# A change to a kernel

A Trainium2 kernel in raw Bass. Each change is traced through the code before it is run; then its result is given, and at the end why.

## The inputs

From the reference program:

~~~python
kernel_name = 'mk_conv_attn_hybrid_d2_conv_nchw512_r4_289ad9'
~~~

The reference program's inputs, by name, type and shape:

~~~text
x: float32 [16, 128, 16, 16]
L0_conv_Wq: float32 [16, 128]
L0_conv_bq: float32 [16]
L0_conv_Wk: float32 [16, 128]
L0_conv_bk: float32 [16]
L0_conv_Wv: float32 [128, 128]
L0_conv_bv: float32 [128]
L0_conv_gamma: float32 [1]
L1_attn_Wq: float32 [128, 128]
L1_attn_Wk: float32 [128, 128]
L1_attn_Wv: float32 [128, 128]
L1_attn_Wo: float32 [128, 128]
L1_ffn_router_w: float32 [128, 8]
L1_ffn_router_b: float32 [8]
L1_ffn_w1: float32 [8, 128, 256]
L1_ffn_b1: float32 [8, 256]
L1_ffn_wg: float32 [8, 256, 256]
L1_ffn_bg: float32 [8, 256]
L1_ffn_wv: float32 [8, 256, 256]
L1_ffn_bv: float32 [8, 256]
L1_ffn_w2: float32 [8, 256, 128]
L1_ffn_b2: float32 [8, 128]
~~~

## The kernel

This version passes the check below. Parts that the changes do not touch are left out, as marked.

~~~python
from contextlib import ExitStack
import concourse.bass as bass
import numpy as np
from concourse import mybir
F32 = mybir.dt.float32
F32R = mybir.dt.float32r
BF16 = mybir.dt.bfloat16
U32 = mybir.dt.uint32
I32 = mybir.dt.int32
ALU = mybir.AluOpType
ACT = mybir.ActivationFunctionType
AX = mybir.AxisListType
B = 16
C = 128
N = 256
P = 128
TPB = N // P
NT = B * TPB
TOK = B * N
KD = 16
H = 8
HD = 16
E = 8
TOP = 2
FF = 256
# ... lines 26 to 30 left out
QROWS = STACK + 3
LOADS = 6
# ... lines 33 to 50 stand in the diff
    v = items * per
    if isinstance(v, int):
        if cap is not None:
            v = min(v, cap * per)
        if v <= 0:
            return
    eng.wait_ge(sem, v)
def done(eng, sem, images, per=1, extra=0):
# ... lines 59 to 64 left out
def waits_after(eng, met, waits, most=None):
# ... lines 66 to 80 left out
def need_after(eng, met, *waits):
    waits_after(eng, met, waits)
def part(t, a):
    return t[:, a:6 - a:5 - 2 * a, :]
def halves(t):
    return t[:].rearrange("p (a n) -> p a n", a=2)
def live(b):
    return not isinstance(b, int) or 0 <= b < B
def folds(t):
    return isinstance(t, int) and 0 <= t < E
def at_step(t, at):
# ... lines 92 to 99 stand in the diff
    for t in range(FIRST):
        step(t, t % 2)
    with eng.Fori(FIRST, LAST - 1, 2) as i:
        for u in range(2):
# ... lines 104 to 139 stand in the diff
        def sb(name, shape, dt=F32):
            return ctx.enter_context(nc.sbuf_tensor(name, shape, dt))
        def ps(name, shape, dt=F32):
            return ctx.enter_context(nc.psum_tensor(name, shape, dt))
        def sem(name):
# ... lines 145 to 155 stand in the diff
        ones = sb("ones", [P, P], BF16)
        neg_half = sb("neg_half", [P, B])
# ... lines 158 to 165 left out
        xn = [sb(f"xn{p}", [P, N]) for p in range(2)]
        xs = [sb(f"xs{p}", [P, N]) for p in range(2)]
        kvT = [sb(f"kvT{p}", [P, TPB, C + KD]) for p in range(2)]
        qz = [sb(f"qz{p}", [P, N]) for p in range(2)]
        vkz = [sb(f"vkz{p}", [P, C]) for p in range(2)]
        x1 = [sb(f"x1{p}", [P, N]) for p in range(2)]
# ... lines 172 to 177 left out
        tn1 = [sb(f"tn1{p}", [P, TPB, C]) for p in range(2)]
        xnT = [sb(f"xnT{p}", [P, N]) for p in range(2)]
        parts = [sb(f"parts{p}", [P, 6, N], BF16) for p in range(2)]
        rest = [sb(f"rest{p}", [P, 2 * N]) for p in range(2)]
# ... lines 182 to 186 left out
        oT = [sb(f"oT{p}", [P, 16, 32]) for p in range(2)]
        rden = [sb(f"rden{p}", [P, 16]) for p in range(2)]
        onrm = [sb(f"onrm{p}", [P, 16, 32]) for p in range(2)]
# ... lines 190 to 196 left out
        rows = [sb(f"rows{p}", [P, 2, TPB, ROW]) for p in range(2)]
# ... lines 198 to 208 left out
        mask = [sb(f"mask{p}", [P, TPB, E], BF16) for p in range(2)]
        cum = [sb(f"cum{p}", [P, TPB, E], BF16) for p in range(2)]
# ... lines 211 to 220 stand in the diff
        tiles_e = sb("tiles_e", [P, E])
        upto = sb("upto", [P, E, E])
        ends = sb("ends", [P, E])
        te = sb("te", [P, ST])
# ... lines 225 to 234 stand in the diff
        vring = sb("vring", [P, RING, TPB * C])
        prob = sb("prob", [P, H, TPB, N])
        MX = [ps(f"MX{i}", [P, 2, N]) for i in range(2)]
        EX = [ps(f"EX{i}", [P, 2, N]) for i in range(2)]
# ... lines 239 to 246 stand in the diff
            col[name] = cs[:, at:at + n]
            at += n
        gavg, ident, wkv, wq, bkv_b = (col[k] for k in ("gavg", "ident", "wkv", "wq", "bkv"))
# ... lines 250 to 311 stand in the diff
                sp.dma_start(w1s[:], w1_t[bass.ds(e, 1)].rearrange("o (k f) d -> f (o k) d", f=P)
                             ).then_inc(s["fold_ld"], 16)
                for n, w in enumerate((wg, wv)):
# ... lines 315 to 325 stand in the diff
                if live(b):
                    ring = b % RING if isinstance(b, int) else sp.snap(b % RING)
                    done(sp, s["mT_ok"], b + 1)
                    for part in range(3):
                        d = qst[STACK + part:STACK + part + 1, bass.ds(ring, 1), :]
                        sp.dma_start(d.rearrange("p o (r t) -> p (o r) t", t=P),
# ... lines 332 to 334 left out
                if live(b):
# ... lines 336 to 339 left out
                    for dst, runs in ((qst, ((0, 3), (0, 2), (0, 1))), (kst, ((3, 6), (4, 6), (5, 6)))):
                        row = 0
# ... lines 342 to 355 left out
            steps(sp, step, B + 5)
            pad_slots(sp, range(E // 2), "pad_st")
            sp.wait_ge(s["vk_mm"], B)
            sp.wait_ge(s["pad_st"], 16 * (E // 2 + 1))
            sp.wait_ge(s["pad2_st"], 16 * (E // 2))
# ... lines 361 to 381 stand in the diff
                sp.dma_start(out[2 * g:2 * g + 2].rearrange("b c n -> c b n"),
                             fin[2 * g // (B // 2)][:, b:b + 2, :]).then_inc(s["out_st"], 16)
            sp.wait_ge(s["out_st"], 16 * B // 2)
        @block.gpsimd
        def _(pool):
            for p in range(2):
                pool.memset(vaug[p][:], 0.0).then_inc(s["z_pool"], 1)
            pool.wait_ge(s["z_pool"], 2)
            for p in range(2):
                pool.memset(vaug[p][:, :, :, HD:HD + 1], 1.0).then_inc(s["z_pool"], 1)
            pool.memset(neg_half[:], -0.5).then_inc(s["z_pool"], 1)
            pool.wait_ge(s["z_pool"], 5)
            pool.memset(kst[STACK:P, :, :], 1.0).then_inc(s["z_pool"], 1)
            pool.wait_ge(s["z_pool"], 6)
            pool.memset(ones[:], 1.0).then_inc(s["ones_ok"], 1)
            def group_roots(lo, hi, again):
                pool.wait_ge(s["g_eps"], again + 1)
                pool.tensor_tensor(grstd[:, lo:hi], gvar[:, lo:hi], neg_half[:, lo:hi],
# ... lines 400 to 422 stand in the diff
                for k in range(TPB):
                    pool.indirect_dma_start(
                        out=slots, out_offset=bass.IndirectOffsetOnAxis(ap=dest[q][:, n, k:k + 1], axis=0),
                        in_=rows[q][:, n, k, :], in_offset=None).then_inc(s[f"row_st{q}"], 16)
            def step(t, p):
# ... lines 428 to 466 left out
            def root(b, q, nm, ve, rs, nb, nm_ok, ve_ok, rs_ok, nb_ok, used):
                done(pool, s[used], b - 1, TPB)
                done(pool, s[ve_ok], b + 1)
                pool.tensor_tensor(rs[q][:], ve[q][:], neg_half[:, 0:TPB], ALU.pow).then_inc(s[rs_ok], 1)
                done(pool, s[nm_ok], b + 1)
# ... lines 472 to 487 stand in the diff
            act.dma_start(cs[:, N_FIRST:], cols[:, N_FIRST:]).then_inc(s["c_ld"], 16)
            def head_exp(b, h):
                done(act, s["ex_mm"], b, H, h + 1)
                done(act, s["pv_mm"], b - 1, 2, h // 4 + 1)
                act.activation(prob[:, h, :, :], EX[h % 2][:], ACT.Exp, scale=SCALE).then_inc(s["ex_ok"], 1)
            def norm_x(b, p):
# ... lines 494 to 496 left out
                act.activation(xn[p][:], pick(X, b), ACT.Identity, scale=grstd[:, bass.ds(b, 1)],
                               bias=gshift[:, bass.ds(b, 1)]).then_inc(s["xn_ok"], 1)
            def norm_plus_x(b, p):
                done(act, s["x1_ok"], b - 1)
                act.activation(xs[p][:], pick(X, b), ACT.Identity, scale=grstd1[:, bass.ds(b, 1)],
                               bias=gshift[:, bass.ds(b, 1)]).then_inc(s["xs_ok"], 1)
# ... lines 503 to 507 left out
            def step(t, p):
# ... lines 509 to 534 left out
                if live(b):
                    done(act, s["qk_mm"], b + 1)
                    done(act, s["parts_st"], b - 1, 16)
                    act.copy(part(parts[q], 0), halves(W[0])).then_inc(s["hi_ok"], 1)
                b, q = t, p
                if live(b):
                    done(act, s["q_mm"], b + 1)
                    act.activation(qz[q][0:KD, :], W[2][0:KD, 0:N], ACT.Identity,
                                   bias=bq_c).then_inc(s["q_ok"], 1)
                b, q = t - 6, p
# ... lines 545 to 551 stand in the diff
                    act.copy(part(parts[q], 1), halves(rest[q])).then_inc(s["mid_ok"], 1)
# ... lines 553 to 560 left out
                if live(b):
                    done(act, s["v_mm"], b + 1)
                    done(act, s["vaug_ok"], b - RING + 1)
                    act.copy(pick(vring, b % RING), W[2][:, 0:N]).then_inc(s["v_ok"], 1)
                b, q = t - 6, p
                if live(b):
                    done(act, s["route"], b, ROUTE, 1)
# ... lines 568 to 575 stand in the diff
                b, q = t, p
                if live(b):
                    done(act, s["t1_mm"], b + 1)
                    act.copy(pick(T, TPB * b, TPB), W[2][:, 0:N]).then_inc(s["T_ok"], 1)
                if e:
                    head_exp(t - 4, 3)
# ... lines 582 to 588 stand in the diff
                    norm_x(t + 1, o)
# ... lines 590 to 596 left out
                if live(b):
                    done(act, s["mT_mm"], b + 1)
                    done(act, s["mrow_ld"], b - 1, 48)
                    act.copy(mrow[q][:], W[2][0:3 * H * TPB, 0:P // 2].bitcast(BF16)).then_inc(s["mT_ok"], 1)
            act.wait_ge(s["f_ld"], 16)
            act.wait_ge(s["c_ld"], 16)
            act.wait_ge(s["g_shift"], 2)
            norm_x(0, 0)
# ... lines 605 to 637 stand in the diff
        @block.vector
        def _(dve):
            for z in (qz[0], qz[1], vkz[0], vkz[1]):
                dve.memset(z[:], 0.0).then_inc(s["z_dve"], 1)
            for z in (cum[1], mask[1]):
                dve.memset(z[:], 0.0).then_inc(s["z_cum"], 1)
# ... lines 644 to 654 left out
                dve.tensor_tensor(gtmp[:, v], gagg[:, v, 0], gagg[:, v, 0], ALU.mult).then_inc(s["g_sq"], 1)
                dve.wait_ge(s["g_sq"], again + 1)
                dve.tensor_tensor(gagg[:, v, 1], gagg[:, v, 1], gtmp[:, v], ALU.add).then_inc(s["g_m2"], 1)
# ... lines 658 to 663 left out
                dve.tensor_tensor(gtmp[:, v], gall[:, v, 0], gall[:, v, 0], ALU.mult).then_inc(s["g_sqm"], 1)
                dve.wait_ge(s["g_sqm"], again + 1)
                dve.tensor_tensor(gvar[:, v], gall[:, v, 1], gtmp[:, v], ALU.subtract).then_inc(s["g_var"], 1)
# ... lines 667 to 685 left out
            def along(v, k):
                return v.rearrange("p (o n) -> p o n", o=1).broadcast_to([P, k, v.shape[1]])
# ... lines 688 to 743 left out
                    dve.tensor_tensor(pickd[q][:, c], onehot[q][:, c], slot[q][:], ALU.mult).then_inc(s["route"], 1)
# ... lines 745 to 770 left out
            def step(t, p):
# ... lines 772 to 845 left out
                if live(b):
                    stats(b, q, st2, ag2, ve2, nm2, "t2_ok", "bn2", "agg2", "ve2_ok", "nm2_ok", "nb2_ok", route)
                if at_step(t, 0):
                    channel_stats(GN_FIRST, B)
                if at_step(t, 1):
# ... lines 851 to 870 stand in the diff
                dve.wait_ge(s["tab"], n_tab[0])
            dve.tensor_tensor(cend[:], cum[1][:, 1], mask[1][:, 1], ALU.add).then_inc(s["cend_ok"], 1)
            dve.wait_ge(s["cnt_mm"], 1)
            dve.wait_ge(s["pv_mm"], 2 * B)
# ... lines 875 to 881 stand in the diff
            tab(dve.tensor_reduce(ends[:], upto[:], AX.X, ALU.add))
            tab(dve.tensor_tensor(past, tile_no.rearrange("p (j o) -> p j o", o=1).broadcast_to([P, ST, E]),
                                  along(ends[:], ST), ALU.is_ge))
            tab(dve.tensor_reduce(te[:], past, AX.X, ALU.add))
# ... lines 886 to 924 stand in the diff
                v = slice(g * (NT // 8), (g + 1) * (NT // 8))
                dve.tensor_tensor(y0[:, v, :], y0[:, v, :], y1[:, v, :], ALU.add).then_inc(s["sum"], 1)
        @block.tensor
        def _(pe):
            def group_means(lo, hi, again):
                pe.wait_ge(s["g_m2"], again + 1)
# ... lines 931 to 972 left out
            def folded(ok, t, per=1):
                need(pe, ok, t if isinstance(t, int) else E, per, E)
            def step(t, p):
# ... lines 976 to 985 left out
                b, q = t, p
# ... lines 987 to 993 stand in the diff
                    mm.then_inc(s["kv_mm"], 1)
                b, q = t - 4, p
                if live(b):
                    done_after(pe, (s["c_ld"], 16), (s["mp2"], b + 1), (s["T_ok"], t), (s["v_ok"], t - 1))
# ... lines 998 to 1030 left out
                if live(b):
# ... lines 1032 to 1035 left out
                    for k in range(TPB):
                        mm = pe.transpose(W[2][:, k * P:(k + 1) * P], rows2[q][:, k, :], ident)
# ... lines 1038 to 1044 left out
                if live(b):
# ... lines 1046 to 1048 left out
                    pe.matmul(W[2][0:KD, 0:N], wq, xn[q][:], start=True, stop=True).then_inc(s["q_mm"], 1)
                b, q = t - 6, p
                if live(b):
# ... lines 1052 to 1058 stand in the diff
                    mm.then_inc(s["rt_mm"], 1)
                maxima(3)
                b, q = t - 1, o
                if live(b):
                    done(pe, s["q_ok"], t + 1)
                    done(pe, s["x2T_ok"], t - 5)
                    for k in range(TPB):
                        mm = pe.matmul(W[2][:, k * C:(k + 1) * C], xnT[q][:, k * P:(k + 1) * P], awv,
# ... lines 1067 to 1079 left out
                if live(b):
# ... lines 1081 to 1083 left out
                    for k in range(TPB):
                        for g in range(2):
                            mm = pe.matmul(W[0][:, k * C:(k + 1) * C], ao[q][:, g, k * P:(k + 1) * P],
# ... lines 1087 to 1091 left out
                if live(b):
                    done(pe, s["x1_ok"], b + 1)
                    done(pe, s["v_ok"], t)
                    for k in range(TPB):
                        mm = pe.transpose(W[2][:, k * P:(k + 1) * P], x1[q][:, k * P:(k + 1) * P], ident)
                    mm.then_inc(s["t1_mm"], 1)
# ... lines 1098 to 1108 stand in the diff
                exps(6, 7)
# ... lines 1110 to 1118 stand in the diff
            pe.wait_ge(s["t2_ok"], B)
# ... lines 1120 to 1167 stand in the diff
                pe.wait_ge(s["sum"], n + 1)
                for k in range(4):
                    mm = pe.matmul(bank[:, k * P:(k + 1) * P], y0[:, 4 * n + k, :], ident, start=False, stop=(k == 3))
                mm.then_inc(s["fin_mm"], 1)
def kernel(**inputs):
# ... lines 1173 to 1175 left out
    tables, pad = constants()
# ... lines 1177 to 1204 left out
~~~

## The check

Each version is built for the chip and then run in the instruction-level simulator with its race detector on. The run must end, and the outputs must be finite and agree with the reference within bounds. A version can fail by a data race, a semaphore race, a deadlock, NaN or inf, wrong values, a read of memory that it has not written, or a refusal by the build. The simulator fills memory that was never written with NaN and refuses most reads of bytes that still belong to an earlier tile.

## Change 1, to the kernel above

~~~diff
--- before.py
+++ after.py
@@ -33,18 +33,21 @@
 PART = 32
 FIRST, LAST = 8, 14
 ROW = C + 2
-SLOTS = TOK + P
-MAXT = TOK // P
-ST = 72
-assert ST >= TOP * TOK // P + E - 1
+PAIR = 2 * P
+SLOTS = TOK + PAIR
+MAXT = TOK // PAIR
+ST = 39
+assert ST >= (TOP * TOK + E * (PAIR - 1)) // PAIR
+LANES = 6
+WORDS = -(-ST // 8)
 ROUTE = 22
 GN_FIRST = 4
-SPARE = ST - TOP * TOK // P
+SPARE = ST - TOP * TOK // PAIR
 PADS = E + SPARE
 FIRST_COLS = (("gavg", P), ("ident", P), ("wkv", C + KD), ("wq", KD), ("bkv", C + KD), ("bq", 1), ("gamma", 1))
 LATER_COLS = (("lower", P), ("awq", C), ("awk", C), ("awv", C), ("awo", 2 * C), ("rw", E), ("rb", E),
-              ("target", 2 * NT), ("prefer", E), ("first_slot", E), ("step128", MAXT), ("upto", E * E),
-              ("tile_no", ST), ("powers", 4))
+              ("target", 2 * NT), ("prefer", E), ("first_slot", E), ("step", MAXT), ("upto", E * E),
+              ("tile_no", ST), ("powers", 8))
 N_FIRST = sum(n for _, n in FIRST_COLS)
 N_COLS = N_FIRST + sum(n for _, n in LATER_COLS)
 def need(eng, sem, items, per=1, cap=None):
@@ -92,8 +95,6 @@
     return isinstance(t, int) and t == at
 def within(j):
     return not isinstance(j, int) or 0 <= j < ST
-def in_lane(i, lane, lanes=4):
-    return (i - lane) * (16 // lanes) + 16
 def pick(t, i, n=1):
     return t[:, bass.ds(i, n), :].rearrange("p a n -> p (a n)")
 def steps(eng, step, last):
@@ -104,36 +105,25 @@
             step(i + u, u)
     for t in range(LAST, last):
         step(t, t % 2)
-def tiles(eng, tile, after, before=0):
-    for j in range(before, 8):
-        tile(j, j % 8)
-    with eng.Fori(8, ST - 8, 8) as i:
-        for u in range(8):
-            tile(i + u, u)
-    for j in range(ST - 8, ST + after):
-        tile(j, j % 8)
-def tiles_by_four(eng, tile, packed, after, before):
-    experts = [None]
-    def with_experts(j, r):
-        if r % 4 == 0:
-            experts[0] = eng.value_load(packed[0:1, bass.ds(j // 4, 1)], min_val=0, max_val=E ** 8 - 1)
-        tile(j, r % 4, experts[0])
-    tiles(eng, with_experts, after, before)
-def expert_of(experts, r, back=0):
-    return (experts // E ** (4 + r - back)) % E
+def expert_words(eng, packed):
+    return [eng.value_load(packed[0:1, g:g + 1], min_val=0, max_val=E ** 8 - 1) for g in range(WORDS)]
+def expert_of(eng, words, j):
+    return eng.snap((words[j // 8] // E ** (j % 8)) % E)
 def constants():
     row = np.arange(P)
-    pad = np.zeros((PADS, P, ROW), np.float32)
-    pad[:, :, C + 1] = TOP * TOK + np.arange(PADS * P).reshape(PADS, P)
-    tok = row[:, None, None] + P * np.arange(NT)[None, None, :] + TOK * np.arange(TOP)[None, :, None]
+    pad = np.zeros((PADS, PAIR, ROW), np.float32)
+    pad.view(np.uint32)[:, :, C + 1] = TOP * TOK + np.arange(PADS * PAIR).reshape(PADS, PAIR)
+    tok = NT * row[:, None, None] + np.arange(NT)[None, None, :] + TOK * np.arange(TOP)[None, :, None]
     tables = {
         "gavg": np.kron(np.eye(P // 4), np.full((4, 4), 0.25)), "ident": np.eye(P),
         "lower": np.triu(np.ones((P, P)), 1),
-        "target": tok.reshape(P, -1), "prefer": E - np.arange(E), "first_slot": SLOTS * np.arange(E),
-        "step128": P * np.arange(MAXT), "upto": np.tril(np.ones((E, E))).ravel(), "tile_no": np.arange(ST),
-        "powers": E ** np.arange(4),
+        "prefer": E - np.arange(E), "first_slot": SLOTS * np.arange(E),
+        "step": PAIR * np.arange(MAXT), "upto": np.tril(np.ones((E, E))).ravel(), "tile_no": np.arange(ST),
+        "powers": E ** np.arange(8),
     }
-    return {name: v.astype(np.float32) for name, v in tables.items()}, pad
+    tables = {name: v.astype(np.float32) for name, v in tables.items()}
+    tables["target"] = tok.reshape(P, -1).astype(np.uint32).view(np.float32)
+    return tables, pad
 def hybrid_block(nc, x, cols, w1_t, b1, wg, bg, wv, bv2, w2, b2, pad, out):
     ctx = ExitStack()
     with ctx:
@@ -145,11 +135,10 @@
             return ctx.enter_context(nc.semaphore(name))
         X = sb("X", [P, B, N])
         T = sb("T", [P, NT, C])
-        Ah = sb("Ah", [P, E, 2 * FF], F32R)
-        Al = sb("Al", [P, E, 2 * FF], F32R)
-        bias = sb("bias", [P, E, 2 * FF])
+        A = sb("A", [P, E, 2 * FF])
+        bias = sb("bias", [P, E, 4])
         w2s = sb("w2s", [P, E, FF // P, C])
-        b2r = sb("b2r", [P, E, C], BF16)
+        b2s = sb("b2s", [P, E, C])
         cs = sb("cs", [P, N_COLS])
         idb = sb("idb", [P, P], BF16)
         tri = sb("tri", [P, P], BF16)
@@ -211,10 +200,11 @@
         slot = [sb(f"slot{p}", [P, TPB, E]) for p in range(2)]
         pickd = [sb(f"pickd{p}", [P, 2, TPB, E]) for p in range(2)]
         dest = [sb(f"dest{p}", [P, 2, TPB], U32) for p in range(2)]
-        bgv = sb("bgv", [P, 2 * FF])
+        b1c = sb("b1c", [P, E, FF // P])
+        bgvr = sb("bgvr", [4 * E, P])
+        bgvT = sb("bgvT", [P, 4 * E])
         w1s = sb("w1s", [P, FF // P, C])
         wgv = sb("wgv", [P, FF // P, 2 * FF])
-        b1s = sb("b1s", [P, FF // P])
         cend = sb("cend", [P, E], BF16)
         cnt = sb("cnt", [P, E])
         cnt_i = sb("cnt_i", [P, E], I32)
@@ -225,10 +215,9 @@
         tstart = sb("tstart", [P, ST])
         toff = sb("toff", [P, ST])
         toff2 = sb("toff2", [P, ST])
-        te1 = sb("te1", [P, ST])
-        te4 = sb("te4", [P, ST // 4, 4])
-        four = sb("four", [P, ST // 4 + 2])
-        packed = sb("packed", [P, ST // 4 + 1], I32)
+        te1 = sb("te1", [P, WORDS * 8])
+        te8 = sb("te8", [P, WORDS, 8])
+        packed = sb("packed", [P, WORDS], I32)
         table_b = sb("table_b", [P, ST], I32)
         qst = sb("qst", [P, RING, H * N], BF16)
         kst = sb("kst", [P, RING, H * N], BF16)
@@ -239,8 +228,8 @@
         PV = ps("PV", [P, 2, N])
         W = [ps(f"W{i}", [P, 512]) for i in range(3)]
         scr = nc.dram_tensor("qk_parts", (B, 6, P, N), BF16, kind="Internal").ap()
-        slots = nc.dram_tensor("slots", (E * SLOTS + SPARE * P, ROW), F32, kind="Internal").ap()
-        res = nc.dram_tensor("res", (TOP * TOK + PADS * P, C), F32, kind="Internal").ap()
+        slots = nc.dram_tensor("slots", (E * SLOTS + SPARE * PAIR, ROW), F32, kind="Internal").ap()
+        res = nc.dram_tensor("res", (TOP * TOK + PADS * PAIR, C), F32, kind="Internal").ap()
         rows2 = [r[:, 0, :, 0:C] for r in rows]
         at, col = 0, {}
         for name, n in FIRST_COLS + LATER_COLS:
@@ -250,62 +239,65 @@
         bq_c, gamma_c = col["bq"][0:KD], col["gamma"][0:KD]
         awq, awk, awv, rw, rb_b = (col[k] for k in ("awq", "awk", "awv", "rw", "rb"))
         awo = col["awo"].rearrange("p (g c) -> p g c", g=2)
-        tgt = col["target"].rearrange("p (k j) -> p k j", k=2)
+        tgt = col["target"].bitcast(U32).rearrange("p (k j) -> p k j", k=2)
         prefer = col["prefer"]
         first_slot = col["first_slot"]
-        step128 = col["step128"]
+        slot_step = col["step"]
         upto_c = col["upto"]
         tile_no = col["tile_no"]
         powers = col["powers"]
-        xt = [kvT[k % 2][:, k // 2, 0:ROW] for k in range(4)]
-        tag = sb("tag", [P, 8, 2])
-        ttarget = sb("ttarget", [P, 8], U32)
-        xh = [sb(f"xh{p}", [P, P], F32R) for p in range(2)]
-        xl = [sb(f"xl{p}", [P, P], F32R) for p in range(2)]
-        hb = rest
-        sg = xs
-        gt = xn
-        gT = x1
-        ys = [tn1[k % 2][:, k // 2, :] for k in range(4)]
+        bgv = bgvT[:].rearrange("p (n e k) -> p e n k", n=2, e=E)
+        def pair_of_rows(t, flat):
+            return t[:].rearrange(flat)[:, 0:2 * ROW].rearrange("p (k c) -> p k c", c=ROW)
+        xt = ([pair_of_rows(t, "p k n -> p (k n)") for t in kvT] + [pair_of_rows(t, "p a r -> p (a r)") for t in oT]
+              + [pair_of_rows(t, "p a r -> p (a r)") for t in onrm])
+        target = [t[:, :, C + 1:C + 2].bitcast(U32) for t in xt]
+        xT = [sb(f"xT{p}", [P, PAIR]) for p in range(2)]
+        Ae = [sb(f"Ae{p}", [P, 2 * FF]) for p in range(2)]
+        sg = [halves(t) for t in rest]
+        gT = [sb(f"gT{p}", [P, FF // P, PAIR]) for p in range(2)]
+        yb = [sb(f"yb{p}", [P, 2, C]) for p in range(2)]
+        ys = [sb(f"ys{p}", [P, 2, C]) for p in range(4)]
         y0 = X[:].rearrange("p b n -> p (b n)").rearrange("p (t c) -> p t c", c=C)
         spare = prob[:].rearrange("p h k n -> p (h k n)")
         past = spare[:, 0:ST * E].rearrange("p (j e) -> p j e", e=E)
         pastn = spare[:, ST * E:2 * ST * E].rearrange("p (j e) -> p j e", e=E)
         cmp_ = spare[:, 2 * ST * E:2 * ST * E + E * MAXT].rearrange("p (e j) -> p e j", e=E)
-        b2s, b2_rest = spare[:, 0:E * C], spare[:, E * C:2 * E * C]
-        b2_parts = [spare[:, (4 + k) * E * C // 2:(5 + k) * E * C // 2].bitcast(BF16) for k in range(2)]
         y1 = prob[:].rearrange("p h k n -> p (h k n)").rearrange("p (t c) -> p t c", c=C)
         banks = [t[:].rearrange("p a n -> p (a n)") for t in (*MX, *EX)] + [
             PV[:].rearrange("p a n -> p (a n)"), W[0][:], W[1][:], W[2][:]]
+        gate_b = [t[:] for t in EX]
+        val_b = [PV[:], W[0][:].rearrange("p (a n) -> p a n", a=2)]
+        y_b = [W[1 + p][:, 0:2 * C].rearrange("p (k c) -> p k c", c=C) for p in range(2)]
         fin = [t[:].rearrange("p r n -> p (r n)").bitcast(F32)[:, 0:B // 2 * N].rearrange("p (b n) -> p b n", n=N)
                for t in (qst, kst)]
-        names = """x_ld0 x_ld1 x_ld2 x_ld3 f_ld c_ld z_pool z_dve z_four g_bn g_ag g_sq g_m2 g_mm g_all g_sqm g_var
+        names = """x_ld0 x_ld1 x_ld2 x_ld3 f_ld c_ld z_pool z_dve g_bn g_ag g_sq g_m2 g_mm g_all g_sqm g_var
             g_eps g_rstd g_shift idb_ok xn_ok xs_ok kv_mm kv_ok q_mm q_ok vk_mm vk_ok out_mm x1_ok
             t1_mm T_ok bn1 agg1 nm1_ok ve1_ok rs1_ok nb1_ok tn1_ok t2_mm xnT_ok qk_mm hi_ok rest_ok
             mid_ok lo_ok v_mm v_ok vaug_ok parts_st stack_ld mx_mm mx_ok mp0 mr0 mp1 mp2 mT_mm mT_ok
             mrow_ld ex_mm ex_ok pv_mm oT_ok rden_ok onrm_ok ao_ok wo_mm t2_ok bn2 agg2 nm2_ok ve2_ok
-            rs2_ok nb2_ok tn2_ok t3_mm x2T_ok rt_mm lg_ok z_cum z_b2 ones_ok w_ld fold_ld bgv_ld
-            fold_mm Ah_ok Al_ok fbias_mm bias_ok route lexp_ok rank_mm copy_ok tag_ok gate_ok
+            rs2_ok nb2_ok tn2_ok t3_mm x2T_ok rt_mm lg_ok z_cum ones_ok w_ld fold_ld bgv_ld bgvT_mm bgvT_ok
+            fold_mm A_ok fbias_mm bias_ok route lexp_ok rank_mm copy_ok tag_ok gate_ok
             row_st0 row_st1 cend_ok cnt_mm cnt_ok tab tab_ok pad_st pad2_st slot_ld0 slot_ld1
-            slot_ld2 slot_ld3 xT_mm xh_ok xl_ok gv_mm first_ok second_ok sg_ok gt_ok gT_mm gT_ok
-            y_mm ys_ok b2_ok b2_ld res_st0 res_st1 res_st2 res_st3 sum fin_mm fin_ok out_st tags_ok
-            ttarget_ok y_ld0 y_ld1 y_ld2 y_ld3""".split()
+            slot_ld2 slot_ld3 slot_ld4 slot_ld5 xT_mm xT_ok Ae_ok gate_mm val_mm sg_ok gT_ok
+            y_mm yb_ok ys_ok b2_ld res_st0 res_st1 res_st2 res_st3 sum fin_mm fin_ok out_st
+            y_ld0 y_ld1 y_ld2 y_ld3""".split()
         s = {n: sem(n) for n in names}
         def pad_slots(eng, experts, pad_ok):
             eng.wait_ge(s["cnt_ok"], 1)
             for e in experts:
                 n_e = eng.value_load(cnt_i[0:1, e:e + 1], min_val=0, max_val=TOK)
-                eng.dma_start(slots[bass.ds(n_e + e * SLOTS, P), :], pad[e]).then_inc(s[pad_ok], 16)
+                eng.dma_start(slots[bass.ds(n_e + e * SLOTS, PAIR), :], pad[e]).then_inc(s[pad_ok], 16)
         def rows_sent(eng, b, q):
             if not isinstance(b, int) or b >= 0:
-                eng.wait_ge(s[f"row_st{q}"], TOP * TPB * in_lane(b, q, 2))
+                eng.wait_ge(s[f"row_st{q}"], TOP * TPB * ((b - q) * 8 + 16))
         block = ctx.enter_context(nc.Block())
         @block.sync
         def _(sp):
             for g in range(4):
                 sp.dma_start(X[:, 4 * g:4 * g + 4, :],
                              x[4 * g:4 * g + 4].rearrange("b c n -> c b n")).then_inc(s[f"x_ld{g}"], 16)
-            sp.dma_start(b2s.rearrange("p (e c) -> p e c", e=E), b2.partition_broadcast(P)).then_inc(s["b2_ld"], 16)
+            sp.dma_start(b2s[:], b2.partition_broadcast(P)).then_inc(s["b2_ld"], 16)
             sp.dma_start(w2s[:], w2.rearrange("e (k f) c -> f e k c", f=P)).then_inc(s["w_ld"], 16)
             def load_expert(e):
                 need(sp, s["fbias_mm"], e)
@@ -315,11 +307,11 @@
                     sp.dma_start(wgv[:, :, n * FF:(n + 1) * FF],
                                  w[bass.ds(e, 1)].rearrange("o (k f) n -> f (o k) n", f=P)
                                  ).then_inc(s["fold_ld"], 16)
-                sp.dma_start(b1s[:], b1[bass.ds(e, 1)].rearrange("o f k -> (o f) k")).then_inc(s["fold_ld"], 16)
-                need(sp, s["bias_ok"], e)
-                for n, v in enumerate((bg, bv2)):
-                    sp.dma_start(bgv[:, n * FF:(n + 1) * FF], v[e].partition_broadcast(P)).then_inc(s["bgv_ld"], 16)
-            sp.dma_start(slots[E * SLOTS:, :].rearrange("(t p) c -> t p c", p=P), pad[E:]).then_inc(s["pad_st"], 16)
+            sp.dma_start(slots[E * SLOTS:, :].rearrange("(t p) c -> t p c", p=PAIR), pad[E:]).then_inc(s["pad_st"], 16)
+            sp.dma_start(b1c[:], b1.rearrange("e f k -> f e k")).then_inc(s["bgv_ld"], 16)
+            for n, v in enumerate((bg, bv2)):
+                sp.dma_start(bgvr[2 * E * n:2 * E * (n + 1), :], v.rearrange("e (k f) -> (e k) f", f=P)
+                             ).then_inc(s["bgv_ld"], 16)
             load_expert(0)
             def step(t, p):
                 b, q = t - 4, p
@@ -361,21 +353,24 @@
             for p in range(2):
                 sp.wait_ge(s[f"row_st{p}"], 16 * 4 * B // 2)
             sp.wait_ge(s["tab_ok"], 2)
-            def load_tile(j, r):
-                need(sp, s["xT_mm"], j - 3)
-                need(sp, s["tags_ok"], j - 3)
-                first = sp.value_load(table_b[0:1, bass.ds(j, 1)], min_val=0, max_val=E * SLOTS + (SPARE - 1) * P)
-                sp.dma_start(xt[r % 4], slots[bass.ds(first, P), :]).then_inc(s[f"slot_ld{r % 4}"], 16)
-            tiles(sp, load_tile, 0)
+            sp.wait_ge(s["onrm_ok"], B)
+            sp.wait_ge(s["ao_ok"], B)
+            for j in range(ST):
+                if j >= LANES:
+                    i = j - LANES
+                    sp.wait_ge(s[f"res_st{i % 4}"], 32 * (i // 4 + 1))
+                first = sp.value_load(table_b[0:1, j:j + 1], min_val=0, max_val=E * SLOTS + (SPARE - 1) * PAIR)
+                sp.dma_start(xt[j % LANES], slots[bass.ds(first, PAIR), :].rearrange("(p k) c -> p k c", k=2)
+                             ).then_inc(s[f"slot_ld{j % LANES}"], 16)
             for lane in range(4):
-                sp.wait_ge(s[f"res_st{lane}"], 16 * ST // 4)
+                sp.wait_ge(s[f"res_st{lane}"], 32 * len(range(lane, ST, 4)))
             sp.wait_ge(s["xs_ok"], B)
             sp.wait_ge(s["pv_mm"], 2 * B)
             for g in range(4):
                 for n, y in enumerate((y0, y1)):
                     sp.dma_start(y[:, g * (NT // 4):(g + 1) * (NT // 4), :],
-                                 res[n * TOK + g * (TOK // 4):n * TOK + (g + 1) * (TOK // 4), :].rearrange(
-                                     "(t p) c -> p t c", p=P)).then_inc(s[f"y_ld{g}"], 16)
+                                 res[n * TOK:(n + 1) * TOK, :].rearrange(
+                                     "(p t) c -> p t c", p=P)[:, g * (NT // 4):(g + 1) * (NT // 4), :]).then_inc(s[f"y_ld{g}"], 16)
             for g in range(B // 2):
                 b = 2 * g % (B // 2)
                 sp.wait_ge(s["fin_ok"], g + 1)
@@ -400,23 +395,6 @@
                                    ALU.pow).then_inc(s["g_rstd"], 1)
             group_roots(0, GN_FIRST, 0)
             met = (s["z_pool"], 6)
-            def rounded(o, i):
-                return pool.tensor_scalar(o, i, 1.0, 0.0, ALU.mult, ALU.add)
-            flat = b2r[:].rearrange("p e c -> p (e c)")
-            low = slice(2 * PART, 2 * PART + 1)
-            pool.memset(b2r[:], 0.0).then_inc(s["z_b2"], 1)
-            pool.wait_ge(s["b2_ld"], 16)
-            rounded(b2_parts[0], b2s).then_inc(s["b2_ok"], 1)
-            pool.wait_ge(s["b2_ok"], 1)
-            pool.tensor_tensor(b2_rest, b2s, b2_parts[0], ALU.subtract).then_inc(s["b2_ok"], 1)
-            pool.wait_ge(s["b2_ok"], 2)
-            rounded(b2_parts[1], b2_rest).then_inc(s["b2_ok"], 1)
-            pool.wait_ge(s["b2_ok"], 3)
-            pool.wait_ge(s["z_b2"], 1)
-            rounded(flat[0:1], b2_parts[0][0:1]).then_inc(s["b2_ok"], 1)
-            rounded(flat[PART:PART + 1], b2_parts[1][PART:PART + 1]).then_inc(s["b2_ok"], 1)
-            pool.tensor_tensor(flat[low], b2_rest[low], b2_parts[1][low], ALU.subtract).then_inc(s["b2_ok"], 1)
-            pool.wait_ge(s["b2_ok"], 6)
             def scatter_rows(b, q, n):
                 done_after(pool, met, (s["route"], b + 1, ROUTE), (s["copy_ok"], b + 1),
                            (s["tag_ok"], b + 1), (s["gate_ok"], b + 1))
@@ -472,16 +450,12 @@
                 done(pool, s[rs_ok], b + 1)
                 pool.tensor_tensor(nb[q][:], nm[q][:], rs[q][:], ALU.mult).then_inc(s[nb_ok], 1)
             steps(pool, step, B + 7)
-            def scatter(j, r):
-                if within(j):
-                    need_after(pool, met, (s["tags_ok"], j + 1))
-                    pool.tensor_scalar(ttarget[:, r:r + 1], tag[:, r, 1:2], 1.0, 0.0, ALU.mult,
-                                       ALU.add).then_inc(s["ttarget_ok"], 1)
-                    need_after(pool, met, (s["ys_ok"], j + 1), (s["ttarget_ok"], j + 1))
+            for j in range(ST):
+                for k in range(2):
+                    pool.wait_ge(s["ys_ok"], 2 * j + k + 1)
                     pool.indirect_dma_start(
-                        out=res, out_offset=bass.IndirectOffsetOnAxis(ap=ttarget[:, r:r + 1], axis=0),
-                        in_=ys[r % 4], in_offset=None).then_inc(s[f"res_st{r % 4}"], 16)
-            tiles(pool, scatter, 0)
+                        out=res, out_offset=bass.IndirectOffsetOnAxis(ap=target[j % LANES][:, k, :], axis=0),
+                        in_=ys[j % 4][:, k, :], in_offset=None).then_inc(s[f"res_st{j % 4}"], 16)
         @block.scalar
         def _(act):
             act.dma_start(cs[:, 0:N_FIRST], cols[:, 0:N_FIRST]).then_inc(s["f_ld"], 16)
@@ -545,7 +519,7 @@
                 if live(b):
                     done(act, s["tn2_ok"], b + 1, TPB)
                     act.copy(rows[q][:, 1, :, 0:C], rows[q][:, 0, :, 0:C]).then_inc(s["copy_ok"], 1)
-                    act.copy(rows[q][:, :, :, C + 1], tgt[:, :, bass.ds(TPB * b, TPB)]).then_inc(s["tag_ok"], 1)
+                    act.copy(rows[q][:, :, :, C + 1].bitcast(U32), tgt[:, :, bass.ds(TPB * b, TPB)]).then_inc(s["tag_ok"], 1)
                 b, q = t - 1, o
                 if live(b):
                     done(act, s["rest_ok"], b + 1)
@@ -568,8 +542,6 @@
                     for k in range(TPB):
                         act.activation(lexp[q][:, k, :], lg[q][:, k, :], ACT.Exp,
                                        bias=lneg[q][:, k, :]).then_inc(s["lexp_ok"], 1)
-                if isinstance(t, int) and t == 4:
-                    act.wait_ge(s["b2_ok"], 6)
                 if e:
                     for h in range(3):
                         head_exp(t - 4, h)
@@ -582,7 +554,7 @@
                     head_exp(t - 4, 4)
                 if folds(t):
                     need(act, s["fold_mm"], t + 1)
-                    act.copy(pick(Ah, t), W[1][:]).then_inc(s["Ah_ok"], 1)
+                    act.copy(pick(A, t), W[1][:]).then_inc(s["A_ok"], 1)
                 if e:
                     head_exp(t - 4, 5)
                 if live(t + 1):
@@ -605,33 +577,33 @@
             norm_plus_x(0, 0)
             steps(act, step, B + 6)
             pad_slots(act, range(E // 2, E), "pad2_st")
-            def tile(j, r):
-                p = r % 2
-                i, q = j + 1, 1 - p
+            act.wait_ge(s["tab_ok"], 2)
+            words = expert_words(act, packed)
+            act.wait_ge(s["lo_ok"], B)
+            act.wait_ge(s["bias_ok"], E)
+            for j in range(-2, ST + 1):
+                i, q = j + 2, j % 2
                 if within(i):
                     need(act, s["xT_mm"], i + 1)
-                    need(act, s["gv_mm"], i - 1)
-                    act.copy(xh[q][:], MX[q][:, 0, 0:P]).then_inc(s["xh_ok"], 1)
-                    need(act, s["ttarget_ok"], i - 7)
-                    act.copy(tag[:, (r + 1) % 8, :], xt[(r + 1) % 4][:, C:C + 2]).then_inc(s["tags_ok"], 1)
-                i, q = j - 1, 1 - p
+                    need(act, s["val_mm"], i - 1, 2)
+                    act.copy(xT[q][:], MX[q][:, 0, :]).then_inc(s["xT_ok"], 1)
+                i, q = j, j % 2
                 if within(i):
-                    need(act, s["gt_ok"], i - 1)
-                    need(act, s["first_ok"], i + 1)
-                    act.activation(sg[q][:], hb[q][:, 0:FF], ACT.Silu).then_inc(s["sg_ok"], 1)
-                i, q = j - 2, p
+                    e = expert_of(act, words, i)
+                    need(act, s["gT_ok"], i - 1, 2)
+                    for k in range(2):
+                        act.wait_ge(s["gate_mm"], 2 * i + k + 1)
+                        act.activation(sg[q][:, k, :], gate_b[q][:, k, :], ACT.Silu,
+                                       bias=bias[:, bass.ds(e, 1), k:k + 1].rearrange("p o n -> p (o n)")
+                                       ).then_inc(s["sg_ok"], 1)
+                i, q = j - 1, (j - 1) % 2
                 if within(i):
-                    need(act, s["y_mm"], i - 1)
-                    need(act, s["gT_mm"], i + 1)
-                    act.copy(gT[q][:], (PV[:, 0, :], W[0][:, 0:FF])[q]).then_inc(s["gT_ok"], 1)
-                i, q = j - 3, (r + 1) % 4
-                if within(i):
-                    if not isinstance(i, int) or i >= 4:
-                        act.wait_ge(s[f"res_st{q}"], in_lane(i - 4, q))
-                    need(act, s["y_mm"], i + 1)
-                    act.activation(ys[q], W[1 + q % 2][:, 0:C], ACT.Copy, scale=tag[:, (r + 5) % 8, 0:1]
-                                   ).then_inc(s["ys_ok"], 1)
-            tiles(act, tile, 3, -1)
+                    if i >= 4:
+                        act.wait_ge(s[f"res_st{i % 4}"], 32 * (i // 4))
+                    act.wait_ge(s["yb_ok"], i + 1)
+                    for k in range(2):
+                        act.activation(ys[i % 4][:, k, :], yb[q][:, k, :], ACT.Copy,
+                                       scale=xt[i % LANES][:, k, C:C + 1]).then_inc(s["ys_ok"], 1)
             for n, bank in enumerate(banks):
                 act.wait_ge(s["fin_mm"], n + 1)
                 act.copy(pick(fin[n // 4], 2 * (n % 4), 2), bank).then_inc(s["fin_ok"], 1)
@@ -851,20 +823,18 @@
                     channel_moments(GN_FIRST, B, 1)
                 if at_step(t, 2):
                     group_scales(GN_FIRST, B, 1)
-                if folds(t):
-                    need(dve, s["Ah_ok"], t + 1)
-                    dve.tensor_tensor(pick(Al, t), W[1][:], pick(Ah, t).bitcast(F32),
-                                      ALU.subtract).then_inc(s["Al_ok"], 1)
                 for _ in route:
                     pass
+                if at_step(t, 0):
+                    dve.wait_ge(s["bgvT_mm"], 1)
+                    dve.tensor_copy(bgvT[:], MX[1][:, 0, 0:4 * E]).then_inc(s["bgvT_ok"], 1)
+                    dve.wait_ge(s["bgvT_ok"], 1)
                 if folds(t):
                     need(dve, s["fbias_mm"], t + 1)
-                    dve.wait_ge(s["bgv_ld"], (t + 1) * 32)
-                    dve.tensor_tensor(pick(bias, t), W[0][:], bgv[:], ALU.add).then_inc(s["bias_ok"], 1)
+                    dve.tensor_tensor(bias[:, t, :].rearrange("p (n k) -> p n k", n=2),
+                                      W[0][:, 0:4].rearrange("p (n k) -> p n k", n=2), bgv[:, t], ALU.add).then_inc(s["bias_ok"], 1)
             steps(dve, step, B + 7)
             n_tab = [0]
-            dve.memset(four[:], 0.0).then_inc(s["z_four"], 1)
-            dve.wait_ge(s["z_four"], 1)
             def tab(ins):
                 n_tab[0] += 1
                 ins.then_inc(s["tab"], 1)
@@ -875,7 +845,7 @@
             tab(dve.tensor_copy(cnt[:], W[0][:, 0:E]))
             dve.tensor_copy(cnt_i[:], cnt[:]).then_inc(s["cnt_ok"], 1)
             tab(dve.tensor_tensor(cmp_, cnt[:].rearrange("p (e o) -> p e o", o=1).broadcast_to([P, E, MAXT]),
-                                  along(step128, E), ALU.is_gt))
+                                  along(slot_step, E), ALU.is_gt))
             tab(dve.tensor_reduce(tiles_e[:], cmp_, AX.X, ALU.add))
             tab(dve.tensor_tensor(upto[:], along(tiles_e[:], E), upto_c.rearrange("p (a b) -> p a b", a=E),
                                   ALU.mult))
@@ -886,39 +856,39 @@
             tab(dve.tensor_tensor(pastn, past, along(tiles_e[:], ST), ALU.mult))
             tab(dve.tensor_reduce(tstart[:], pastn, AX.X, ALU.add))
             tab(dve.tensor_tensor(toff[:], tile_no, tstart[:], ALU.subtract))
-            tab(dve.tensor_scalar(toff2[:], toff[:], float(P), None, ALU.mult))
+            tab(dve.tensor_scalar(toff2[:], toff[:], float(PAIR), None, ALU.mult))
             dve.scalar_tensor_tensor(table_b[:], te[:], float(SLOTS), toff2[:], ALU.mult,
                                      ALU.add).then_inc(s["tab_ok"], 1)
-            tab(dve.tensor_scalar(te1[:], te[:], float(E - 1), None, ALU.min))
-            tab(dve.tensor_tensor(te4[:], te1[:].rearrange("p (g u) -> p g u", u=4), along(powers, ST // 4), ALU.mult))
-            tab(dve.tensor_reduce(four[:, 1:ST // 4 + 1], te4[:], AX.X, ALU.add))
-            dve.scalar_tensor_tensor(packed[:], four[:, 1:], float(E ** 4), four[:, 0:ST // 4 + 1], ALU.mult,
-                                     ALU.add).then_inc(s["tab_ok"], 1)
+            tab(dve.memset(te1[:], 0.0))
+            tab(dve.tensor_scalar(te1[:, 0:ST], te[:], float(E - 1), None, ALU.min))
+            tab(dve.tensor_tensor(te8[:], te1[:].rearrange("p (g u) -> p g u", u=8), along(powers, WORDS), ALU.mult))
+            with nc.allow_low_precision(reason="whole numbers below 2 ** 24, summed in float32"):
+                dve.tensor_reduce(packed[:], te8[:], AX.X, ALU.add).then_inc(s["tab_ok"], 1)
             dve.wait_ge(s["tab_ok"], 2)
-            def tile(j, r, experts):
-                p = r % 2
-                i, q = j - 1, 1 - p
+            words = expert_words(dve, packed)
+            dve.wait_ge(s["b2_ld"], 16)
+            for j in range(-2, ST + 1):
+                i, q = j + 2, j % 2
                 if within(i):
-                    e = expert_of(experts, r, 1)
-                    need(dve, s["gv_mm"], i + 1)
-                    for n, ok in enumerate(("first_ok", "second_ok")):
-                        v = slice(n * FF, (n + 1) * FF)
-                        dve.tensor_tensor(hb[q][:, v], EX[q][:, n, :], pick(bias, e)[:, v], ALU.add).then_inc(s[ok], 1)
-                i, q = j + 1, 1 - p
+                    need(dve, s["val_mm"], i - 1, 2)
+                    dve.tensor_copy(Ae[q][:], pick(A, expert_of(dve, words, i))).then_inc(s["Ae_ok"], 1)
+                i, q = j, j % 2
                 if within(i):
-                    need(dve, s["gv_mm"], i - 1)
-                    need(dve, s["xh_ok"], i + 1)
-                    dve.tensor_tensor(xl[q][:], MX[q][:, 0, 0:P], xh[q][:].bitcast(F32),
-                                      ALU.subtract).then_inc(s["xl_ok"], 1)
-                i, q = j - 1, 1 - p
+                    e = expert_of(dve, words, i)
+                    need(dve, s["y_mm"], i - 1)
+                    for k in range(2):
+                        dve.wait_ge(s["val_mm"], 2 * i + k + 1)
+                        dve.wait_ge(s["sg_ok"], 2 * i + k + 1)
+                        dve.scalar_tensor_tensor(gT[q][:, k, :], val_b[q][:, k, :],
+                                                 bias[:, bass.ds(e, 1), 2 + k:3 + k].rearrange("p o n -> p (o n)"),
+                                                 sg[q][:, k, :], ALU.add, ALU.mult).then_inc(s["gT_ok"], 1)
+                i, q = j - 1, (j - 1) % 2
                 if within(i):
-                    need(dve, s["gT_mm"], i - 1)
-                    need(dve, s["second_ok"], i + 1)
-                    need(dve, s["sg_ok"], i + 1)
-                    dve.tensor_tensor(gt[q][:], sg[q][:], hb[q][:, FF:], ALU.mult).then_inc(s["gt_ok"], 1)
-            dve.wait_ge(s["mid_ok"], B)
-            dve.wait_ge(s["lo_ok"], B)
-            tiles_by_four(dve, tile, packed, 1, -1)
+                    e = expert_of(dve, words, i)
+                    need(dve, s["ys_ok"], i - 1, 2)
+                    dve.wait_ge(s["y_mm"], i + 1)
+                    dve.tensor_tensor(yb[q][:], y_b[q], b2s[:, bass.ds(e, 1), :].broadcast_to([P, 2, C]),
+                                      ALU.add).then_inc(s["yb_ok"], 1)
             for g in range(8):
                 if g % 2 == 0:
                     dve.wait_ge(s[f"y_ld{g // 2}"], 32)
@@ -987,7 +957,7 @@
                 if live(b):
                     done(pe, s["xn_ok"], b + 1)
                     done(pe, s["x1_ok"], t)
-                    folded(s["Al_ok"], t)
+                    folded(s["A_ok"], t)
                     for k in range(TPB):
                         mm = pe.matmul(W[1][:, k * (C + KD):(k + 1) * (C + KD)], xn[q][:, k * P:(k + 1) * P],
                                        wkv, start=True, stop=True)
@@ -1052,7 +1022,7 @@
                     done(pe, s["x2T_ok"], b + 1)
                     done(pe, s["vk_ok"], t + 1)
                     done(pe, s["x1_ok"], t)
-                    folded(s["Al_ok"], t)
+                    folded(s["A_ok"], t)
                     for k in range(TPB):
                         mm = pe.matmul(W[1][:, k * E:(k + 1) * E], x2T[q][:, k * P:(k + 1) * P], rw,
                                        start=True, stop=True)
@@ -1098,11 +1068,14 @@
                 exps(3)
                 maxima(7)
                 if folds(t):
-                    pe.wait_ge(s["fold_ld"], (t + 1) * 64)
+                    pe.wait_ge(s["fold_ld"], (t + 1) * 48)
                     done(pe, s["x1_ok"], t + 1)
                     for k in range(FF // P):
                         mm = pe.matmul(W[1][:], w1s[:, k, :], wgv[:, k, :], start=(k == 0), stop=(k == FF // P - 1))
                     mm.then_inc(s["fold_mm"], 1)
+                if at_step(t, 0):
+                    pe.wait_ge(s["bgv_ld"], 48)
+                    pe.transpose(MX[1][:, 0, 0:4 * E], bgvr[:], ident[0:4 * E, 0:4 * E]).then_inc(s["bgvT_mm"], 1)
                 exps(4, 5)
                 if live(t - 4):
                     weigh(t - 4, p, 0)
@@ -1110,9 +1083,10 @@
                 if folds(t):
                     done(pe, s["t2_ok"], t - 4)
                     done(pe, s["rest_ok"], t)
-                    for k in range(FF // P):
-                        mm = pe.matmul(W[0][:], b1s[:, k:k + 1].broadcast_to([P, P]), wgv[:, k, :],
-                                       start=(k == 0), stop=(k == FF // P - 1))
+                    for n in range(4):
+                        for k in range(FF // P):
+                            mm = pe.matmul(W[0][:, n:n + 1], wgv[:, k, n * P:(n + 1) * P], b1c[:, t, k:k + 1],
+                                           start=(k == 0), stop=(k == FF // P - 1))
                     mm.then_inc(s["fbias_mm"], 1)
             steps(pe, step, B + 7)
             pe.wait_ge(s["cend_ok"], 1)
@@ -1120,48 +1094,42 @@
             pe.matmul(W[0][:, 0:E], ones[:], cend[:], start=True, stop=True).then_inc(s["cnt_mm"], 1)
             pe.wait_ge(s["tab_ok"], 2)
             pe.wait_ge(s["w_ld"], 16)
-            pe.wait_ge(s["b2_ok"], 6)
             pe.wait_ge(s["bias_ok"], E)
-            def tile(j, r, experts):
-                p = r % 2
-                i, q = j + 2, (r + 2) % 4
+            words = expert_words(pe, packed)
+            for j in range(-2, ST + 1):
+                i, q = j + 2, j % 2
                 if within(i):
-                    pe.wait_ge(s[f"slot_ld{q}"], in_lane(i, q))
-                    need(pe, s["xl_ok"], i - 1)
-                    pe.transpose(MX[q % 2][:, 0, 0:P], xt[q][:, 0:C], ident).then_inc(s["xT_mm"], 1)
-                i, q = j - 3, 1 - p
+                    pe.wait_ge(s[f"slot_ld{i % LANES}"], 16 * (i // LANES + 1))
+                    need(pe, s["xT_ok"], i - 1)
+                    for k in range(2):
+                        mm = pe.transpose(MX[q][:, 0, k * P:(k + 1) * P], xt[i % LANES][:, k, 0:C], ident)
+                    mm.then_inc(s["xT_mm"], 1)
+                i, q = j, j % 2
                 if within(i):
-                    e = expert_of(experts, r, 3)
-                    need(pe, s["ys_ok"], i - 1)
-                    need(pe, s["gT_ok"], i + 1)
-                    o = W[1 + q][:, 0:C]
-                    pe.matmul(o, ones[:], pick(b2r, e), start=True, stop=False)
-                    for k in range(FF // P):
-                        mm = pe.matmul(o, gT[q][:, k * P:(k + 1) * P],
-                                       w2s[:, bass.ds(e, 1), k, :].rearrange("p o c -> p (o c)"),
-                                       start=False, stop=(k == FF // P - 1))
+                    need(pe, s["sg_ok"], i - 1, 2)
+                    pe.wait_ge(s["Ae_ok"], i + 1)
+                    pe.wait_ge(s["xT_ok"], i + 1)
+                    for n in range(4):
+                        if n == 2:
+                            need(pe, s["gT_ok"], i - 1, 2)
+                        o = (gate_b, val_b)[n // 2][q][:, n % 2, :]
+                        f = slice(n * P, (n + 1) * P)
+                        pe.matmul(o, Ae[q][:, f], xT[q][:], start=True, stop=True
+                                  ).then_inc(s["gate_mm" if n < 2 else "val_mm"], 1)
+                i, q = j - 1, (j - 1) % 2
+                if within(i):
+                    e = expert_of(pe, words, i)
+                    need(pe, s["yb_ok"], i - 1)
+                    pe.wait_ge(s["gT_ok"], 2 * i + 2)
+                    for u in range(2):
+                        for k in range(FF // P):
+                            mm = pe.matmul(y_b[q][:, u, :], gT[q][:, k, u * P:(u + 1) * P],
+                                           w2s[:, bass.ds(e, 1), k, :].rearrange("p o c -> p (o c)"),
+                                           start=(k == 0), stop=(k == FF // P - 1))
                     mm.then_inc(s["y_mm"], 1)
-                i, q = j - 2, p
-                if within(i):
-                    need(pe, s["gT_ok"], i - 1)
-                    need(pe, s["gt_ok"], i + 1)
-                    for k in range(FF // P):
-                        o = (PV[:, 0, :], W[0][:, 0:FF])[q]
-                        mm = pe.transpose(o[:, k * P:(k + 1) * P], gt[q][:, k * P:(k + 1) * P], ident)
-                    mm.then_inc(s["gT_mm"], 1)
-                i, q = j, p
-                if within(i):
-                    e = expert_of(experts, r)
-                    need(pe, s["second_ok"], i - 1)
-                    need(pe, s["xl_ok"], i + 1)
-                    o = EX[q][:].rearrange("p a n -> p (a n)")
-                    pe.matmul(o, xh[q][:], pick(Ah, e), start=True, stop=False)
-                    pe.matmul(o, xh[q][:], pick(Al, e), start=False, stop=False)
-                    pe.matmul(o, xl[q][:], pick(Ah, e), start=False, stop=True).then_inc(s["gv_mm"], 1)
-            tiles_by_four(pe, tile, packed, 3, -2)
-            free = ("xl_ok", "gt_ok", "gT_ok", "ys_ok")
+            free = ((s["xT_ok"], ST), (s["sg_ok"], 2 * ST), (s["gT_ok"], 2 * ST), (s["yb_ok"], ST))
             for n, bank in enumerate(banks):
-                pe.wait_ge(s[free[n // 2]], ST)
+                pe.wait_ge(*free[n // 2])
                 for k in range(4):
                     pe.matmul(bank[:, k * P:(k + 1) * P], T[:, 4 * n + k, :], ident, start=(k == 0), stop=False)
             for n, bank in enumerate(banks):
~~~

### Trace

1. Hunks, in order.
 - Constants: PAIR 256, SLOTS 4352, MAXT 16, ST 39, SPARE 7, PADS 15, WORDS 5; `pad` and `target` carry uint32 bits, and tokens are numbered `NT * row + j`.
 - SBUF: `A`, `bias` [P,E,4], `b2s`, `b1c`, `bgvr`, `bgvT`, `te8`, `xT`, `Ae`, `gT`, `yb`, `ys`; `xt` becomes six lanes over `kvT`, `oT`, `onrm`; `sg` lies over `rest`.
 - PSUM: gates in EX, values in PV and W[0], y in W[1] and W[2], transposes in MX.
 - Sync: whole-bias loads, 39 unrolled tile loads, y loads by `(p t)`.
 - Pool: b2 splitting gone; two scatters per tile.
 - ACT, DVE, PE: loops over j from -2 to 39 with new semaphores; folded bias computed as columns; new `bgvT` transpose; new `free` list.

2. Are there enough tiles and rows? (8192 + 8*255)//256 = 39, so the assert holds. The 8192 rows need at least 32 tiles, so spare tiles number at most 7. For them te = 8 and the offset is at most 6*256, equal to `(SPARE - 1) * PAIR`. An expert with 4096 rows uses 16 tiles = MAXT, and its pad ends at row 4352 = SLOTS. Every loaded row is written.

3. Do the targets agree? Row p, column j scatters to `NT*p + j` plus the choice offset. The loads use `"(p t) c -> p t c"`, which puts that row at partition p, t = j. Pads reach 8192 + 15*256 - 1, inside `res`. The tag copy runs uint32 to uint32, with values below 2^24, so it is exact. How `kernel` packs `cols` is left out.

4. Expert words: `te1` has 40 places, memset, then 39 written, each under `tab`. A word is at most 8^8 - 1 = 2^24 - 1, exact in fp32, and the reduce into int32 stands inside `allow_low_precision`. `(words[j // 8] // E ** (j % 8)) % E` matches `powers`.

5. Folded bias. `bgvr` row 2E*n + 2e + k transposes to column (n e k), and `bgv[:, t]` is [P,2,2], matching W[0][:, 0:4]. The four column groups each start and stop before the next, so clearing bits harms none. `fold_ld` now gets three increments of 16 per expert, and PE waits 48(t+1). `bgv_ld` gets three, waited as 48. At step 0 PE transposes after fold 0 and DVE waits `bgvT_mm`; PE needs nothing that DVE makes after that copy in order to issue it. MX[1] is next written by `maxima`, fed by parts of which mid and lo need the `rest` that DVE makes from step 1 on, after the copy. The b2 wait at t == 4 went along with the aliasing of `prob` that needed it.

6. Space. Removed: Ah, Al and old bias 49152 bytes, b2r and bgv 4096, xh and xl about 1 KiB each on a partition. Added: A 16384, bias 128, b2s 4096, Ae 4096, xT 2048, gT 4096, yb 2048, ys 4096, and under 1 KiB of small ones. The total falls.

7. Aliased lanes. `kvT` has 288 columns, the others 512; 260 are used. Sync waited `vk_mm` at B, now `onrm_ok` and `ao_ok` at B, and all row scatters, which follow attention. ACT waits `lo_ok` at B before writing `sg` over `rest`. The increments of `onrm_ok` and `ao_ok` stand in omitted lines, but the row scatters already lie downstream of both.

8. Lane reuse. Load j = 6 waits `res_st0` >= 32, both scatters of tile 0. Tile 4 shares that semaphore; ACT waits `res_st0` >= 32 before writing ys[0] for tile 4, so its scatters cannot fill the count. Load 22 (i = 16) waits `res_st0` >= 160. The final counts are 10, 10, 10, 9 tiles times 32.

9. First trips. j = -2: PE transposes tile 0 (`slot_ld0` >= 16), ACT copies xT[0], DVE copies Ae[0]. j = -1: tile 1. j = 0: PE transposes tile 2 after `xT_ok` >= 1, then gates and values of tile 0 after `Ae_ok` >= 1. ACT copies xT for tile 2 after `val_mm` >= 2, then makes sg. DVE copies Ae for tile 2 after `val_mm` >= 2, then makes gT. PE never waits on a product of the same DVE trip before its own values, so no cycle arises.

10. Middle trip j = 20: gates wait `sg_ok` >= 38 (tile 18 read), values `gT_ok` >= 38, xT and Ae rewrites `val_mm` >= 42 (tile 20 finished), gT `y_mm` >= 19, y `yb_ok` >= 18 for tile 19, yb `ys_ok` >= 36. Each frees exactly the two-deep buffer being reused. Last trip j = 39 handles only tile 38.

11. Bank sharing: ACT waits `gate_mm` at `2 * i + k + 1` and reads half 0 of EX[q], while PE may write half 1 of the same bank. The Trainium skill's PSUM page makes any simultaneous use of one bank and quadrant a collision, even at disjoint columns. Can they meet? At j = 20 ACT has first passed `need(act, s["val_mm"], i - 1, 2)` for tile 22, which is `val_mm` >= 42, so both gate matmuls of tile 20 are finished. DVE passes the same wait through Ae.

12. That closes j up to 36 only. At j = 37 and 38, `within(j + 2)` is false and the wait is gone. ACT at 37 must first finish ys of tile 35, which waits yb 35, behind gT 36 on DVE. PE after y 35 goes straight to the two gates of tile 37, so it tends to be finished. At 38 ACT is behind yb 36 and ys 36, while PE does y 36 and the gates. The DVE value reads also follow earlier work. The halves are disjoint bytes, so a byte race is absent; a bank overlap is possible in timing but unlikely.

13. Visibility. DVE reads `A` written by ACT; `cnt_mm` comes from PE after `folded(s["A_ok"], t)` at E. DVE reads its own `bias` after `val_mm`, which PE raises after `bias_ok` >= E. Pool reads `target` after `ys_ok`, which descends from PE's `slot_ld` wait.

14. Operands. `scalar_tensor_tensor` has one PSUM input plus SBUF; Pool touches only SBUF; gate and value matmul outputs are 256 fp32 columns. The y matmul gives token p, half u, matching xt[:, k] and ys. The many `snap` calls use registers; the Trainium skill does not say what the builder's limit is.

15. Finish: MX by `xT_ok` 39, EX by `sg_ok` 78, PV and W[0] by `gT_ok` 78, W[1] and W[2] by `yb_ok` 39. All last readers are covered.

16. No certain fault was found. The riskiest new access is the half-bank read of EX and PV/W[0], closed by the `val_mm` wait for all but the last two tiles, where only timing separates the engines. A pass is forecast, with a bank conflict as the main alternative.

Verdict before the run: it passes the check (chance of passing: 66 in 100).

### Result

The version failed with a data race.

~~~text
PsumBankConflict: PSUM bank conflict (core 0): Activation READ(EX1) and the earlier PE WRITE(EX1) both use PSUM bank 3, partitions 0-31, and nothing orders them: the earlier instruction is PE instruction #1624 and engine Activation is only synchronized with PE instructions through #1623.
Prior Instruction I-11221 :  PE Matmult out=[dt.float32@EX1_set+256:[[512, 128], [1, 256]]] in=[dt.float32@xT1_set:[[256, 128], [1, 256]], dt.float32@Ae1_set+128:[[512, 128], [1, 128]]] start_tensor_calc=True stop_tensor_calc=True tile_size=(128, 128) tile_position=(0, 0)  update:S[gate_mm]++1
Current Instruction I-4344 : ACT Activation out=[dt.float32@rest1_set:[[512, 128], [1, 256]]] in=[dt.float32@EX1_set:[[512, 128], [1, 256]], dt.float32@bias_set:R[Activation_tmp_4342][[32, 128], [1, 1]], 1, 0] func=ActivationFunctionType.Silu  update:S[sg_ok]++1
~~~

## Trying a fix

Step 12 found it: tile 37 has q = 1, so PE #1624, the `EX1_set+256` matmul, is gate n = 1, while ACT's k = 0 read knows only #1623. The repair waits for both gates; DVE's `val_mm` wait has the same slip.

~~~diff
--- before.py
+++ after.py
@@ -593,5 +593,5 @@
                     need(act, s["gT_ok"], i - 1, 2)
                     for k in range(2):
-                        act.wait_ge(s["gate_mm"], 2 * i + k + 1)
+                        act.wait_ge(s["gate_mm"], 2 * i + 2)
                         act.activation(sg[q][:, k, :], gate_b[q][:, k, :], ACT.Silu,
                                        bias=bias[:, bass.ds(e, 1), k:k + 1].rearrange("p o n -> p (o n)")
@@ -878,5 +878,5 @@
                     need(dve, s["y_mm"], i - 1)
                     for k in range(2):
-                        dve.wait_ge(s["val_mm"], 2 * i + k + 1)
+                        dve.wait_ge(s["val_mm"], 2 * i + 2)
                         dve.wait_ge(s["sg_ok"], 2 * i + k + 1)
                         dve.scalar_tensor_tensor(gT[q][:, k, :], val_b[q][:, k, :],
~~~

Both halves of a bank are now written before ACT or DVE reads either, including tiles 37 and 38. PE issues both gates without `sg_ok` of that tile, and both values without its `gT_ok`, so no cycle arises; the totals of 78 still suffice. The remaining risk is a fault behind this one, in the closing loads and sums or in the values, which rest partly on omitted packing lines. Chance of passing: 87 in 100.

The patched version passed the check.

The run confirms that waiting for both gate and both value matmuls gives an order the check accepts. The patch cures the fault and mends the matching DVE wait, a hunk that no run tested alone; the patched version was not run on a chip. It gives up only the overlap of a first-half read with the second matmul in tiles 37 and 38, since earlier tiles were already ordered by the look-ahead wait.

## Why change 1 failed

An unordered pair of accesses by two engines on one bank and the same partitions is an error, even at disjoint columns: the message applies that rule, and the Trainium skill's PSUM page agrees that such an overlap in time raises `PSUM_COLLISION` and can corrupt the read. A chip is therefore exposed too. Before the change, `gv_mm` was incremented only by the last of the three matmuls into a bank, and DVE waited for it before reading either half.

The trace in hindsight. Step 12 went wrong. It found that at j = 37 and 38 "the wait is gone", then set this aside as "possible in timing but unlikely". That assumed the checker needs the accesses to meet in time. The stated check runs a race detector, and step 11 had already named the bank rule. The question was only whether some wait orders ACT's first read and the second gate matmul, in either direction. The printed `2 * i + k + 1` gives 75 at tile 37, `yb_ok` for tile 35 reaches no gate matmul of tile 37, and PE issues that matmul without waiting for `sg_ok` of its own tile, so none does.

"The DVE value reads also follow earlier work" closed nothing either. `sg_ok` follows the gates, not the second value matmul, so W[0] at tile 37 and PV at tile 38 had the same gap. The patched version removes it there as well. Step 16 then treated an unordered pair as a mere alternative, though no wait in the code orders it. The counts 42, 38, 36 and 160 in steps 10 and 8 hold.

To carry over. When two matmuls fill halves of one PSUM bank and a reader waits per half, find the wait that orders the first read and the second matmul where they share partitions, whichever of the two comes first. Repeat this for the last trips, where look-ahead waits drop out, and do not accept likely timing as an order.
